# A change to a kernel

A Trainium2 kernel in Tile for eight cores. Each change is traced through the code before it is run; then its result is given, and at the end why.

## The inputs

From the reference program:

~~~python
kernel_name = 'mk_conv_preact_d2_conv_nchw128_485cb5'
~~~

The reference program's inputs, by name, type and shape, before any split over the cores:

~~~text
x: bfloat16 [16, 128, 128, 128]
L0_conv_w_in: bfloat16 [256, 128]
L0_conv_b_in: bfloat16 [256]
L0_conv_kg_w1: bfloat16 [256, 256]
L0_conv_kg_b1: bfloat16 [256]
L0_conv_kg_w2: bfloat16 [2304, 256]
L0_conv_kg_b2: bfloat16 [2304]
L0_conv_w_out: bfloat16 [128, 256]
L0_conv_b_out: bfloat16 [128]
L1_conv_freq_mask: bfloat16 [1, 128, 1, 1]
L1_conv_amp_w: bfloat16 [128, 128]
L1_conv_amp_b: bfloat16 [128]
L1_conv_phase_w: bfloat16 [128, 128]
L1_conv_phase_b: bfloat16 [128]
~~~

## The kernel

This version passes the check below.

~~~python
import numpy as np
from concourse import mybir, bass
from concourse.libnrt import PhysicalAddress, get_dma_mask_from_physical
from concourse.replica_groups import logical_to_physical_core_id
BF = mybir.dt.bfloat16
F32 = mybir.dt.float32
AF = mybir.ActivationFunctionType
ALU = mybir.AluOpType
AX = mybir.AxisListType
ET = mybir.EngineType
NI, C, HID, NT = 16, 128, 256, 9
RPC, W = 16, 128
PX = RPC * W
NB, NU = 2, 12
GN_EPS = 1e-5
ALL8 = [list(range(8))]
BATCHES = [(0, 2), (2, 5), (5, 10), (10, 16)]
RING = 10
def input_shard_spec():
    return {}
def _constants():
    k = np.arange(128)
    ang = 2 * np.pi * (((k[:, None] + 64) * k[None, :]) % 128) / 128
    p1 = np.cos(ang).astype(np.float32)
    q1 = np.sin(ang).astype(np.float32)
    grp = (k[:, None] // 4 == k[None, :] // 4).astype(np.float32) / (32.0 * RPC * W)
    eye = np.eye(128, dtype=np.float32)
    base = np.stack([p1, q1, grp, eye], 1)
    border = np.zeros((8, 128, 4 * 8 + 252), np.float32)
    mask = np.zeros((8, 128, 2), np.float32)
    for r in range(8):
        mask[r, :, 0] = float(r > 0)
        mask[r, :, 1] = float(r < 7)
        for dy in range(3):
            for dx in range(3):
                t = dy * 3 + dx
                def val(h, w):
                    hh, ww = 16 * r + h + dy - 1, w + dx - 1
                    return 0.0 if (0 <= hh < 128 and 0 <= ww < 128) else -1.0
                for h in range(16):
                    for j, w in enumerate((0, 127)):
                        border[r, t, (h // 8) * 16 + (h % 2) * 8 + (h % 8 // 2) * 2 + j] = val(h, w) * (1 - 2 * (h % 2))
                for w in range(1, 127):
                    border[r, t, 32 + w - 1] = val(0, w)
                    border[r, t, 158 + w - 1] = -val(15, w)
    return base, border, mask
def kernel(tc, ins, outs):
    nc = tc.nc
    ins = {k: v[tuple(slice(None) for _ in v.shape)] for k, v in ins.items()}
    x, out = ins["x"], outs[0]
    base_np, border_np, mask_np = _constants()
    base_d = nc.inline_tensor(base_np, name="cbase")
    border_d = nc.inline_tensor(border_np, name="cborder")
    mask_d = nc.inline_tensor(mask_np, name="cmask")
    pid = nc.partition_id()
    from contextlib import ExitStack
    with ExitStack() as es:
        P = lambda name, bufs, **kw: es.enter_context(tc.tile_pool(name=name, bufs=bufs, **kw))
        cp = P("const", 1)
        wk = P("work", 2)
        sm = P("small", 2)
        pc = P("pc", 5, space=bass.MemoryType.PSUM)
        po = P("po", 2, space=bass.MemoryType.PSUM)
        ps = P("ps", 1, space=bass.MemoryType.PSUM)
        dp = P("dram", 1, space=bass.MemoryType.DRAM)
        def small(shape, dt, name, tag=None, bufs=None):
            kw = {} if bufs is None else {"bufs": bufs}
            return sm.tile(shape, dt, name=name, tag=tag or name, **kw)
        def psmall(name):
            return ps.tile([128, 512], F32, name=name, tag="ps")
        E_TOP, E_BOT = ((pid + 7) % 8) * RPC + RPC - 1, ((pid + 1) % 8) * RPC
        xt = {}
        def load_x(i, eng, halo=True):
            xt[i] = cp.tile([128, 18, W], BF, name=f"x{i}", tag="xr", bufs=RING)
            eng.dma_start(out=xt[i][:, 1:17, :], in_=x[i, :, bass.ds(pid * RPC, RPC), :])
            if halo:
                load_halo(i, eng)
        def load_halo(i, eng):
            eng.dma_start(out=xt[i][:, 0, :], in_=x[i, :, bass.ds(E_TOP, 1), :].rearrange("c h w -> c (h w)"))
            eng.dma_start(out=xt[i][:, 17, :], in_=x[i, :, bass.ds(E_BOT, 1), :].rearrange("c h w -> c (h w)"))
        def where(i):
            for bi, (a, b) in enumerate(BATCHES):
                if a <= i < b:
                    return bi, i - a
        lst = [small([128, b - a, 3], F32, f"lst{a}", tag=f"lst{a}", bufs=1) for a, b in BATCHES]
        def xflat(i):
            return xt[i][:, 1:17, :].rearrange("p h w -> p (h w)")
        def stat_sum(i):
            bi, j = where(i)
            junk = wk.tile([128, PX], BF, name=f"jk{i}", tag="e")[:] if i < 2 else xflat(i)
            nc.vector.tensor_scalar(out=junk, in0=xflat(i), scalar1=1.0, scalar2=0.0, op0=ALU.mult, op1=ALU.add, accum_out=lst[bi][:, j, 0:1])
        def stat_sq(i, k, dve=False):
            bi, j = where(i)
            v = xflat(i)[:, k * 1024:(k + 1) * 1024]
            acc_ = lst[bi][:, j, 1 + k:2 + k]
            if dve:
                junk = wk.tile([128, PX], BF, name=f"jk{i}_{k}", tag="e")
                nc.vector.scalar_tensor_tensor(out=junk[:, 0:1024], in0=v, scalar=1.0, in1=v, op0=ALU.mult, op1=ALU.mult, accum_out=acc_)
            else:
                junk = wk.tile([128, 1024], BF, name=f"ja{i}_{k}", tag="jq", bufs=1)
                nc.scalar.activation(out=junk[:], in_=v, func=AF.Square, accum_out=acc_)
        batch_ev = {}
        def batch_exchange(bi):
            a, b = BATCHES[bi]
            n = b - a
            every = small([128, 8, n, 3], F32, f"ev_b{bi}", tag="ev", bufs=1)
            with tc.collective(replica_groups=ALL8, shared_outs=[every[:]], sems=1) as cc:
                cc.remote_dma_broadcast_einops(every[:].rearrange("p r n k -> p r (n k)"), lst[bi][:].rearrange("p n k -> p (n k)"), remote_sem=cc.sems[0], repeat="R p f -> S p R f")
                cc.wait_inc(cc.sems[0], 16, acquire=[every[:]])
            batch_ev[bi] = every
        I32 = mybir.dt.int32
        clock = [0]
        due = {}
        chains = []
        def defer(k, f):
            due.setdefault(clock[0] + k, []).append(f)
        def run_slot(fs):
            clock[0] += 1
            for f in due.pop(clock[0], []):
                f()
            for f in fs:
                f()
        def tick():
            while chains:
                if next(chains[0], "end") != "end":
                    return
                chains.pop(0)
        def finish_chains():
            while chains:
                tick()
        def drain():
            while due:
                run_slot(())
            finish_chains()
        def rsqrt_of_var(y, g0, g1, name, n):
            v = small([128, n, 1], F32, f"v_{name}", tag=f"v{n}")
            t = small([128, n, 1], F32, f"rt_{name}", tag=f"rt{n}")
            nc.vector.tensor_tensor(out=v[:], in0=g0, in1=g0, op=ALU.mult)
            yield
            nc.vector.tensor_tensor(out=v[:], in0=g1, in1=v[:], op=ALU.subtract)
            yield
            nc.vector.tensor_scalar(out=v[:], in0=v[:], scalar1=0.0, scalar2=GN_EPS, op0=ALU.max, op1=ALU.add)
            yield
            nc.vector.tensor_scalar(out=t[:].bitcast(I32), in0=v[:].bitcast(I32), scalar1=1, scalar2=None, op0=ALU.logical_shift_right)
            yield
            nc.vector.tensor_scalar(out=y[:].bitcast(I32), in0=t[:].bitcast(I32), scalar1=-1.0, scalar2=float(0x5F3759DF), op0=ALU.mult, op1=ALU.add)
            yield
            for _ in range(3):
                nc.vector.tensor_tensor(out=t[:], in0=y[:], in1=y[:], op=ALU.mult)
                yield
                nc.vector.scalar_tensor_tensor(out=t[:], in0=t[:], scalar=-0.5, in1=v[:], op0=ALU.mult, op1=ALU.mult)
                yield
                nc.vector.scalar_tensor_tensor(out=y[:], in0=t[:], scalar=1.5, in1=y[:], op0=ALU.add, op1=ALU.mult)
                yield
        man = es.enter_context(tc.manual_schedule(engines={ET.PE, ET.Activation, ET.DVE, ET.Pool, ET.SP}))
        load_x(0, nc.sync, halo=False)
        load_x(1, nc.sync, halo=False)
        base = cp.tile([128, 4, 128], F32, name="base")
        nc.scalar.dma_start(out=base[:], in_=base_d[:, :, :])
        win = wk.tile([128, 2, C], BF, name="win", tag="yb0")
        nc.scalar.dma_start(out=win[:], in_=ins["L0_conv_w_in"].rearrange("(h o) c -> o h c", h=2))
        w1 = wk.tile([128, 2, HID], BF, name="w1", tag="yb0")
        nc.scalar.dma_start(out=w1[:], in_=ins["L0_conv_kg_w1"].rearrange("(h o) c -> o h c", h=2))
        w2 = []
        for h in range(2):
            w2.append(wk.tile([128, NT, HID], BF, name=f"w2_{h}", tag="wt"))
            nc.gpsimd.dma_start(out=w2[h][:], in_=ins["L0_conv_kg_w2"].rearrange("(h o t) j -> o h t j", h=2, t=NT)[:, h])
        vec = cp.tile([128, 8], BF, name="vec")
        for j, (nm, n) in enumerate([("L0_conv_b_in", 2), ("L0_conv_kg_b1", 2)]):
            nc.scalar.dma_start(out=vec[:, 2 * j:2 * j + 2], in_=ins[nm].rearrange("(h p) -> p h", h=2))
        binr = cp.tile([16, HID], BF, name="binr")
        nc.gpsimd.dma_start(out=binr[:], in_=ins["L0_conv_b_in"].rearrange("(a n) -> a n", a=1).broadcast_to((16, HID)))
        def load_b2(name, eng):
            t = small([16, 2304], BF, f"b2r_{name}", tag="bk", bufs=1)
            eng.dma_start(out=t[:], in_=ins["L0_conv_kg_b2"].rearrange("(a n) -> a n", a=1).broadcast_to((16, 2304)))
            return t
        b2r0 = load_b2("b0", nc.gpsimd)
        load_halo(0, nc.sync)
        border_f = wk.tile([128, 284], F32, name="border_f", tag="x1", bufs=3)
        nc.sync.dma_start(out=border_f[:], in_=border_d[bass.ds(pid, 1), :, :].rearrange("a p f -> p (a f)"))
        mask = cp.tile([128, 2], F32, name="mask")
        nc.sync.dma_start(out=mask[:], in_=mask_d[bass.ds(pid, 1), :, :].rearrange("a p f -> p (a f)"))
        for j, nm in enumerate(["L0_conv_b_out", "L1_conv_amp_b", "L1_conv_phase_b"]):
            nc.sync.dma_start(out=vec[:, 4 + j:5 + j], in_=ins[nm].rearrange("(p a) -> p a", a=1))
        nc.sync.dma_start(out=vec[:, 7:8], in_=ins["L1_conv_freq_mask"].rearrange("a c b d -> c (a b d)"))
        wout = wk.tile([128, 2, HID], BF, name="wout", tag="x1", bufs=3)
        nc.sync.dma_start(out=wout[:, 0, :], in_=ins["L0_conv_w_out"])
        nc.sync.dma_start(out=wout[:, 1, 0:128], in_=ins["L1_conv_amp_w"])
        nc.sync.dma_start(out=wout[:, 1, 128:256], in_=ins["L1_conv_phase_w"])
        ones = cp.tile([128, 128], BF, name="ones")
        nc.vector.memset(ones[:], 1.0)
        warm = small([128, 1], F32, "warm", bufs=1)
        nc.scalar.activation(out=warm[:], in_=ones[:, 0:1], func=AF.Mish)
        bkT = [cp.tile([128, HID], BF, name=f"bkT{j}") for j in range(3)]
        for j in range(3):
            nc.vector.memset(bkT[j][:], 0.0)
        identb = cp.tile([128, 128], BF, name="identb")
        nc.vector.tensor_copy(out=identb[:], in_=base[:, 3, :])
        def transpose_blocks(dst, blocks, name, eng):
            pt = pc.tile([128, 4, 128], BF, name=name, tag="pc")
            n = len(blocks)
            for j in range(n):
                nc.tensor.transpose(pt[:, j, :], blocks[j], identb[:])
            if eng is nc.scalar:
                nc.scalar.copy(out=dst, in_=pt[:, 0:n, :])
            else:
                nc.vector.tensor_copy(out=dst, in_=pt[:, 0:n, :])
        winT = cp.tile([128, 2, 128], BF, name="winT")
        w1T = cp.tile([128, 4, 128], BF, name="w1T")
        w2T = cp.tile([128, 36, 128], BF, name="w2T")
        woutT = cp.tile([128, 2, 128], BF, name="woutT")
        stat_sum(0)
        stat_sq(0, 0)
        transpose_blocks(winT[:], [win[:, h, :] for h in range(2)], "twin", nc.vector)
        transpose_blocks(w1T[:], [w1[:, oh, jh * 128:(jh + 1) * 128] for jh in range(2) for oh in range(2)], "tw1", nc.vector)
        stat_sq(0, 1)
        stat_sum(1)
        stat_sq(1, 0)
        stat_sq(1, 1, dve=True)
        batch_exchange(0)
        for i in range(2, 5):
            load_x(i, nc.gpsimd)
        load_halo(1, nc.gpsimd)
        w2b = [w2[h][:, t, jh * 128:(jh + 1) * 128] for h in range(2) for jh in range(2) for t in range(NT)]
        for g in range(9):
            transpose_blocks(w2T[:, 4 * g:4 * g + 4, :], w2b[4 * g:4 * g + 4], f"tw2{g}", nc.scalar)
        w2v = w2T[:].rearrange("p (h jh t) o -> p jh t h o", jh=2, t=NT)
        vf = cp.tile([128, 8], F32, name="vf")
        nc.vector.tensor_copy(out=vf[:], in_=vec[:])
        border = cp.tile([128, 284], BF, name="border")
        nc.vector.tensor_copy(out=border[:], in_=border_f[:])
        s_all = cp.tile([128, NI], F32, name="s_all")
        kd = {bi: dp.tile([b - a, NU, HID], BF, name=f"kd{a}") for bi, (a, b) in enumerate(BATCHES) if bi}
        bkd = {bi: dp.tile([b - a, NT, HID], BF, name=f"bkd{a}") for bi, (a, b) in enumerate(BATCHES) if bi}
        bps = {}
        def hidden(bi):
            a, b = BATCHES[bi]
            n = b - a
            nm = f"b{bi}"
            every = batch_ev[bi]
            pg = psmall(f"pg_{nm}")
            nc.tensor.matmul(pg[:, 0:24 * n], lhsT=base[:, 2, :], rhs=every[:].rearrange("p r n k -> p (r n k)"), start=True, stop=True)
            red = small([128, n, 1], F32, f"red_{nm}", tag=f"red{n}")
            nc.vector.tensor_reduce(out=red[:, :, 0], in_=every[:, :, :, 0].rearrange("p r n -> p n r"), axis=AX.X, op=ALU.add)
            g = small([128, n, 3], F32, f"g_{nm}", tag=f"g{n}")
            nc.vector.tensor_reduce(out=g[:], in_=pg[:, 0:24 * n].rearrange("p (r n k) -> p n k r", r=8, k=3), axis=AX.X, op=ALU.add)
            nc.vector.tensor_tensor(out=g[:, :, 1:2], in0=g[:, :, 1:2], in1=g[:, :, 2:3], op=ALU.add)
            s = small([128, n, 1], F32, f"s_{nm}", tag=f"s{n}")
            if bi == 0:
                for _ in rsqrt_of_var(s, g[:, :, 0:1], g[:, :, 1:2], nm, n):
                    pass
            else:
                chains.append(rsqrt_of_var(s, g[:, :, 0:1], g[:, :, 1:2], nm, n))
                for _ in range(3):
                    yield
                finish_chains()
            zf = small([128, n, 1], F32, f"zf_{nm}", tag=f"zf{n}")
            nc.vector.scalar_tensor_tensor(out=zf[:], in0=red[:], scalar=1.0 / (8 * PX), in1=g[:, :, 0:1], op0=ALU.mult, op1=ALU.subtract)
            z = small([128, n, 1], BF, f"z_{nm}", tag=f"z{n}")
            nc.vector.tensor_tensor(out=z[:], in0=zf[:], in1=s[:], op=ALU.mult)
            yield
            pp = psmall(f"pp_{nm}")
            for h in range(2):
                nc.tensor.matmul(pp[:, h * n:(h + 1) * n], lhsT=winT[:, h, :], rhs=z[:, :, 0], start=True, stop=True)
            pooled = small([128, 2, n], BF, f"pl_{nm}", tag=f"pl{n}")
            for h in range(2):
                nc.vector.tensor_scalar(out=pooled[:, h, :], in0=pp[:, h * n:(h + 1) * n], scalar1=vf[:, h:h + 1], scalar2=None, op0=ALU.add)
            zm = small([128, n, 1], BF, f"zm_{nm}", tag=f"zm{n}")
            nc.vector.scalar_tensor_tensor(out=zm[:], in0=g[:, :, 0:1], scalar=-1.0, in1=s[:], op0=ALU.mult, op1=ALU.mult)
            nc.vector.tensor_copy(out=s_all[:, a:b], in_=s[:, :, 0])
            yield
            ph = psmall(f"ph_{nm}")
            for oh in range(2):
                for jh in range(2):
                    nc.tensor.matmul(ph[:, oh * n:(oh + 1) * n], lhsT=w1T[:, jh * 2 + oh, :], rhs=pooled[:, jh, :], start=(jh == 0), stop=(jh == 1))
            yield ph, zm
        def shifted_bias(bi, zm):
            n = BATCHES[bi][1] - BATCHES[bi][0]
            pb = psmall(f"pb_b{bi}")
            nc.tensor.matmul(pb[0:n, 0:HID], lhsT=zm[:, :, 0], rhs=winT[:].rearrange("p h o -> p (h o)"), start=True, stop=True)
            bp = small([16, HID], BF, f"bp_b{bi}", tag="bp", bufs=1)
            nc.vector.tensor_tensor(out=bp[0:n, :], in0=pb[0:n, 0:HID], in1=binr[0:n, :], op=ALU.add)
            bps[bi] = bp
        def batch(bi):
            a, b = BATCHES[bi]
            n = b - a
            nm = f"b{bi}"
            for r in hidden(bi):
                if r is None:
                    yield
            ph, zm = r
            hcx = small([128, 2, n], BF, f"hcx_{nm}", tag=f"hcx{n}")
            for h in range(2):
                nc.vector.tensor_scalar(out=hcx[:, h, :], in0=ph[:, h * n:(h + 1) * n], scalar1=vf[:, 2 + h:3 + h], scalar2=0.0, op0=ALU.add, op1=ALU.max)
            b2r = load_b2(nm, nc.gpsimd)
            yield
            shifted_bias(bi, zm)
            yield
            ksb = small([16, NU, HID], BF, f"ksb_{nm}", tag="ksb", bufs=1)
            b2v = b2r[:].rearrange("p (o t) -> p t o", t=NT)
            for t0 in range(0, NT, 2):
                nt = min(2, NT - t0)
                pk = psmall(f"pk_{nm}_{t0}")
                for jh in range(2):
                    nc.tensor.matmul(pk[0:n, 0:nt * HID], lhsT=hcx[:, jh, :], rhs=w2v[:, jh, t0:t0 + nt], start=(jh == 0), stop=(jh == 1))
                o = t0 if t0 < 6 else t0 + 3
                nc.vector.tensor_tensor(out=ksb[0:n, o:o + nt, :], in0=pk[0:n, 0:nt * HID].rearrange("p (t o) -> p t o", t=nt), in1=b2v[0:n, t0:t0 + nt, :], op=ALU.add)
                yield
            bk = small([16, NT, HID], BF, f"bk_{nm}", tag="bk", bufs=1)
            for q, o in enumerate((0, 3, 9)):
                nc.vector.tensor_tensor(out=bk[0:n, 3 * q:3 * q + 3], in0=ksb[0:n, o:o + 3], in1=bps[bi][0:n, :].rearrange("p (a o) -> p a o", a=1).broadcast_to((n, 3, HID)), op=ALU.mult)
                yield
            nc.sync.dma_start(out=bkd[bi][:], in_=bk[0:n, :, :])
            winograd(ksb[0:n], nm)
            nc.sync.dma_start(out=kd[bi][:], in_=ksb[0:n])
            yield
        def winograd(k, nm):
            n = k.shape[0]
            e02 = small([128, 3, HID], BF, f"e02_{nm}", tag="e02", bufs=1)
            nc.vector.tensor_tensor(out=e02[0:n], in0=k[:, 0:3], in1=k[:, 9:12], op=ALU.add)
            nc.vector.tensor_tensor(out=k[:, 6:9], in0=e02[0:n], in1=k[:, 3:6], op=ALU.subtract)
            nc.vector.tensor_tensor(out=k[:, 3:6], in0=e02[0:n], in1=k[:, 3:6], op=ALU.add)
            nc.vector.tensor_scalar(out=k[:, 3:9], in0=k[:, 3:9], scalar1=0.5, scalar2=None, op0=ALU.mult)
        kbs = {}
        b2d = b2r0[0:1, :].rearrange("p (o t) -> p t o", t=NT)
        def kernel_bias(pts, k, t0, nt):
            nc.tensor.matmul(pts[k][:, 0:nt * HID], lhsT=ones[0:1, :], rhs=b2d[:, t0:t0 + nt, :], start=True, stop=False)
        def direct(i, hb, pts=None, tap_engines="vvvvv"):
            kb = kbs[i] = wk.tile([128, NU, HID], BF, name=f"kb{i}", tag="kb", bufs=1)
            for k, t0 in enumerate(range(0, NT, 2)):
                nt = min(2, NT - t0)
                if pts is None:
                    pt = psmall(f"pk{i}_{t0}")
                    kernel_bias([pt], 0, t0, nt)
                else:
                    pt = pts[k]
                for jh in range(2):
                    nc.tensor.matmul(pt[:, 0:nt * HID], lhsT=hb[:, jh, :], rhs=w2v[:, jh, t0:t0 + nt], start=False, stop=(jh == 1))
                o = t0 if t0 < 6 else t0 + 3
                src = pt[:, 0:nt * HID].rearrange("p (t o) -> p t o", t=nt)
                if tap_engines[k] == "v":
                    nc.vector.tensor_copy(out=kb[:, o:o + nt], in_=src)
                else:
                    nc.scalar.copy(out=kb[:, o:o + nt], in_=src)
                yield
            bk = small([16, NT, HID], BF, f"bk{i}", tag="ksb", bufs=1)
            bpv = bps[0][0:2, :].rearrange("p (a o) -> p a o", a=1).broadcast_to((2, 3, HID))
            for o in (0, 3, 9):
                nc.vector.tensor_tensor(out=bk[0:2, min(o, 6):min(o, 6) + 3, :], in0=kb[0:2, o:o + 3], in1=bpv, op=ALU.mult)
                if i:
                    yield
            nc.sync.dma_start(out=bkT[i][0:NT, :], in_=bk[i:i + 1, :, :])
            winograd(kb[:], f"d{i}")
            yield
            if i == 0:
                weight_tensor(0)
            yield
        wts, biases = {}, {}
        def load_kernels(i):
            bi, j = where(i)
            kbs[i] = wk.tile([128, NU, HID], BF, name=f"kb{i}", tag="kb", bufs=1)
            nc.gpsimd.dma_start(out=kbs[i][:], in_=kd[bi][j:j + 1].broadcast_to((128, NU, HID)))
            nc.gpsimd.dma_start(out=bkT[i % 3][0:NT, :], in_=bkd[bi][j])
        def weight_tensor(i):
            kb = kbs[i]
            ws = wk.tile([128, HID], BF, name=f"ws{i}", tag="ws")
            nc.vector.tensor_scalar(out=ws[:], in0=winT[:].rearrange("p h o -> p (h o)"), scalar1=s_all[:, i:i + 1], scalar2=None, op0=ALU.mult)
            wt = wts[i] = wk.tile([128, NU, HID], BF, name=f"wt{i}", tag="wt")
            eng = nc.vector if i in (0, 1, 2, 3, 5, 6, 10) else nc.gpsimd
            for sl in ((slice(0, 128), slice(128, 256)) if i == 0 else (slice(0, 256),)):
                eng.tensor_tensor(out=wt[:, :, sl], in0=kb[:, :, sl], in1=ws[:, sl].rearrange("p (a o) -> p a o", a=1).broadcast_to((128, NU, sl.stop - sl.start)), op=ALU.mult)
        def weight_bias(i):
            pbias = psmall(f"pbias{i}")
            for h in range(2):
                nc.tensor.matmul(pbias[:, h:h + 1], lhsT=bkT[i % 3][:, h * 128:(h + 1) * 128], rhs=ones[:, 0:1], start=True, stop=True)
            bias = biases[i] = small([128, 2], F32, f"bias{i}", tag="bias")
            nc.vector.tensor_copy(out=bias[:], in_=pbias[:, 0:2])
        ds = {}
        def xform_tiles(i):
            if i not in ds:
                ds[i] = (wk.tile([128, 16, W], BF, name=f"e{i}", tag="e"), wk.tile([128, 2, 8, W], BF, name=f"d{i}", tag="d"))
        def xform_e(i, half):
            xform_tiles(i)
            if half == 0:
                nc.vector.tensor_scalar(out=xt[i][:, 0, :], in0=xt[i][:, 0, :], scalar1=mask[:, 0:1], scalar2=None, op0=ALU.mult)
            else:
                nc.vector.tensor_scalar(out=xt[i][:, 17, :], in0=xt[i][:, 17, :], scalar1=mask[:, 1:2], scalar2=None, op0=ALU.mult)
            a = 8 * half
            nc.vector.tensor_tensor(out=ds[i][0][:, a:a + 8, :], in0=xt[i][:, a:a + 8, :], in1=xt[i][:, a + 2:a + 10, :], op=ALU.subtract)
        def xform_d(i, u, eng):
            xform_tiles(i)
            eng.tensor_tensor(out=ds[i][1][:, u], in0=xt[i][:, 2:17:2, :], in1=xt[i][:, 1:16:2, :], op=ALU.subtract if u else ALU.add)
        hs = {}
        pend = []
        def flush_mish():
            while pend:
                i, b, h, yb = pend.pop()
                nc.scalar.activation(out=yb[:], in_=yb[:], func=AF.Mish, bias=biases[i][:, h:h + 1], scale=1.0)
                hs[i, b, h] = yb
        def output_row(yb, u, pt, sd):
            if u == 0:
                nc.vector.tensor_tensor(out=yb[:, 0:8:2, :], in0=pt[:], in1=sd[u][:], op=ALU.add)
            else:
                nc.vector.tensor_tensor(out=yb[:, 1:8:2, :], in0=sd[u][:], in1=pt[:], op=ALU.subtract)
            tick()
        def conv(i, b, h, fill=()):
            wt, (de, d12) = wts[i], ds[i]
            rows = {0: de[:, 8 * b:8 * b + 8:2, :], 3: de[:, 8 * b + 1:8 * b + 8:2, :], 1: d12[:, 0, 4 * b:4 * b + 4, :], 2: d12[:, 1, 4 * b:4 * b + 4, :]}
            hsl = slice(h * 128, (h + 1) * 128)
            yb = wk.tile([128, 8, W], BF, name=f"yb{i}_{b}_{h}", tag=f"yb{h}")
            bkt = bkT[i % 3][:, hsl]
            m = {}
            for n, u in enumerate((1, 2, 0, 3)):
                pt = pc.tile([128, 4, W], F32, name=f"pc{i}_{b}_{h}_{u}", tag="pc")
                last = 2 if u in (1, 2) else None
                for k, dx in enumerate((1, 0, 2)):
                    lo, hi = max(0, 1 - dx), W - max(0, dx - 1)
                    nc.tensor.matmul(pt[:, :, lo:hi], lhsT=wt[:, u * 3 + dx, hsl], rhs=rows[u][:, :, lo + dx - 1:hi + dx - 1], start=(k == 0), stop=(k == last))
                if u in (1, 2):
                    m[u] = wk.tile([128, 4, W], BF, name=f"m{i}_{b}_{h}_{u}", tag=f"m{u}")
                    nc.scalar.copy(out=m[u][:], in_=pt[:])
                else:
                    par = 0 if u == 0 else 1
                    if u == 0 and b == 0:
                        nc.tensor.matmul(pt[:, 0, 1:W - 1], lhsT=bkt, rhs=border[:, 32:158], start=False, stop=False)
                    if u == 3 and b == NB - 1:
                        nc.tensor.matmul(pt[:, 3, 1:W - 1], lhsT=bkt, rhs=border[:, 158:284], start=False, stop=False)
                    nc.tensor.matmul(pt[:, :, 0:W:W - 1], lhsT=bkt, rhs=border[:, b * 16 + par * 8:b * 16 + par * 8 + 8].rearrange("p (a b) -> p a b", a=4), start=False, stop=True)
                    defer(1, lambda u=u, pt=pt: output_row(yb, u, pt, sd))
                if u == 0:
                    flush_mish()
                    sd = {0: wk.tile([128, 4, W], BF, name=f"s{i}_{b}_{h}", tag="s"), 3: wk.tile([128, 4, W], BF, name=f"t{i}_{b}_{h}", tag="t")}
                    nc.vector.tensor_tensor(out=sd[0][:], in0=m[1][:], in1=m[2][:], op=ALU.add)
                    tick()
                    nc.vector.tensor_tensor(out=sd[3][:], in0=m[1][:], in1=m[2][:], op=ALU.subtract)
                    tick()
                run_slot(fill[n])
            pend.append((i, b, h, yb))
        x1s, acc = {}, {}
        def outproj(i, b, j):
            if b == 0 and j == 0:
                x1s[i] = wk.tile([128, PX], BF, name=f"x1_{i}", tag="x1", bufs=3)
                acc[i] = small([128, 2, 4], F32, f"acc{i}", tag="acc", bufs=4)
            q = 2 * b + j
            pt = po.tile([128, 512], F32, name=f"po{i}_{q}", tag="po")
            for h in range(2):
                nc.tensor.matmul(pt[:], lhsT=woutT[:, h, :], rhs=hs[i, b, h][:].rearrange("p a b -> p (a b)")[:, j * 512:(j + 1) * 512], start=(h == 0), stop=(h == 1))
            x1 = x1s[i][:, q * 512:(q + 1) * 512]
            def residual():
                nc.vector.scalar_tensor_tensor(out=x1, in0=pt[:], scalar=vf[:, 4:5], in1=xt[i][:, 1 + 4 * q:5 + 4 * q, :].rearrange("p a b -> p (a b)"), op0=ALU.add, op1=ALU.add, accum_out=acc[i][:, 0, q:q + 1])
                tick()
            def square():
                junk = wk.tile([128, 512], BF, name=f"jq{i}_{q}", tag="jq", bufs=1)
                nc.scalar.activation(out=junk[:], in_=x1, func=AF.Square, accum_out=acc[i][:, 1, q:q + 1])
            defer(1, residual)
            defer(2, square)
        evs = {}
        class Gather:
            def __init__(self, i):
                self.i = i
                self.every = small([128, 8, 2, 4], F32, f"evg{i}", tag="evg", bufs=3)
                self.cm = tc.collective(replica_groups=ALL8, shared_outs=[self.every[:]], sems=1)
                self.cc = self.cm.__enter__()
            def run(self):
                cc, i, every = self.cc, self.i, self.every
                cc.remote_dma_broadcast_einops(every[:].rearrange("p r k q -> p r (k q)"), acc[i][:].rearrange("p k q -> p (k q)"), remote_sem=cc.sems[0], repeat="R p f -> S p R f")
                cc.wait_inc(cc.sems[0], 16, acquire=[every[:]])
                evs[i] = every
                self.cm.__exit__(None, None, None)
        class Output:
            def __init__(self, j):
                self.j, self.np = j, 4
                self.rv = [wk.tile([128, 7, PX // 2], BF, name=f"rv{j}_{b}", tag="recv", bufs=3) for b in range(NB)]
                self.cm = tc.collective(replica_groups=ALL8, shared_outs=[t[:] for t in self.rv], sems=self.np, stream="out", alternate_barrier_sems=True)
                self.cc = self.cm.__enter__()
            def send(self, y):
                cc, rv, j, n = self.cc, self.rv, self.j, self.np
                w = PX // n
                piece = lambda b: rv[b * w // (PX // 2)][:, :, b * w % (PX // 2):b * w % (PX // 2) + w]
                for arm in tc.SwitchCoreId([ET.Pool, ET.SP], n=128):
                    r = arm.logical % 8
                    if r == 0:
                        cc.wait_entry_barrier(synchronizes=[t[:] for t in rv])
                        nc.sync.dma_start(out=out[j, :, 0:RPC, :].rearrange("c h w -> c (h w)"), in_=y[:])
                        for b in range(n):
                            cc.wait_inc(cc.sems[b], 7 * 8, acquire=[piece(b)])
                            o = out[j, :, RPC:128, :].rearrange("c (r h) w -> c r (h w)", r=7)[:, :, b * w:(b + 1) * w]
                            nc.sync.dma_start(out=o, in_=piece(b))
                    else:
                        tgt = logical_to_physical_core_id(arm.logical - r, arm.pa.node_id)
                        pa = PhysicalAddress.from_phys(tgt, node_id=arm.pa.node_id)
                        m = get_dma_mask_from_physical(arm.pa.phys, tgt)
                        bits = [b for b in range(16) if m >> b & 1][:8]
                        for b in range(n):
                            cc.remote_dma(piece(b)[:, r - 1, :], y[:, b * w:(b + 1) * w], remote_sem=cc.sems[b], pid=pa.pnc, routing_id=pa.rid, dma_engine_mask=sum(1 << b for b in bits))
                self.cm.__exit__(None, None, None)
        l1 = {}
        def prep_chain(i):
            pg = psmall(f"pg_g{i}")
            nc.tensor.matmul(pg[:, 0:64], lhsT=base[:, 2, :], rhs=evs[i][:].rearrange("p r k q -> p (r k q)"), start=True, stop=True)
            g = small([128, 1, 2], F32, f"gg{i}", tag="gg")
            nc.vector.tensor_reduce(out=g[:, 0, :], in_=pg[:, 0:64].rearrange("p (r k q) -> p k r q", r=8, k=2), axis=AX.XY, op=ALU.add)
            s = small([128, 1, 1], F32, f"sg{i}", tag="s1")
            yield
            yield from rsqrt_of_var(s, g[:, :, 0:1], g[:, :, 1:2], f"g{i}", 1)
            sm_ = small([128, 1], F32, f"smn{i}", tag="smn")
            nc.vector.tensor_tensor(out=sm_[:], in0=s[:, 0, :], in1=g[:, 0, 0:1], op=ALU.mult)
            yield
            m1 = small([128, 128], BF, f"m1_{i}", tag="m1")
            nc.vector.tensor_scalar(out=m1[:], in0=mT[:], scalar1=s[:, 0, :], scalar2=None, op0=ALU.mult)
            l1[i] = (m1, sm_)
        def prep1(i):
            chains.append(prep_chain(i))
        def prep2(i):
            finish_chains()
            m1, sm_ = l1[i]
            pb = psmall(f"pb1_{i}")
            nc.tensor.matmul(pb[:, 0:1], lhsT=mT[:], rhs=sm_[:], start=True, stop=True)
            b1 = small([128, 1], F32, f"b1_{i}", tag="b1")
            l1[i] = (m1, b1)
            defer(1, lambda: nc.vector.tensor_tensor(out=b1[:], in0=c1[:], in1=pb[:, 0:1], op=ALU.subtract))
        def layer1(i, q):
            m1, b1 = l1[i]
            x1 = x1s[i][:, q * 512:(q + 1) * 512]
            pt = po.tile([128, 512], F32, name=f"pl{i}_{q}", tag="po")
            nc.tensor.matmul(pt[:], lhsT=m1[:], rhs=x1, start=True, stop=True)
            r = wk.tile([128, 512], BF, name=f"r{i}_{q}", tag="r")
            def add():
                nc.vector.tensor_tensor(out=x1, in0=r[:], in1=x1, op=ALU.add)
                tick()
            defer(1, lambda: nc.scalar.activation(out=r[:], in_=pt[:], func=AF.Relu, bias=b1[:], scale=1.0))
            defer(2, add)
        mT = cp.tile([128, 128], F32, name="mT")
        c1 = cp.tile([128, 1], F32, name="c1")
        def static_l1():
            awpf = wk.tile([128, 4, 128], F32, name="awpf", tag="x1", bufs=3)
            nc.vector.tensor_copy(out=awpf[:, 0:2, :], in_=wout[:, 1, :].rearrange("p (a n) -> p a n", a=2))
            t1 = awpf[:, 2:4, :]
            transpose_blocks(woutT[:], [wout[:, 0, h * 128:(h + 1) * 128] for h in range(2)], "twout", nc.vector)
            yield
            pm = psmall("pm1")
            for a in range(2):
                nc.tensor.matmul(pm[:, a * 128:(a + 1) * 128], lhsT=awpf[:, a, :], rhs=base[:, a, :], start=True, stop=True)
            nc.vector.tensor_scalar(out=t1.rearrange("p a n -> p (a n)"), in0=pm[:, 0:256], scalar1=vf[:, 7:8], scalar2=1.0 / 128, op0=ALU.mult, op1=ALU.mult)
            yield
            pm = psmall("pm2")
            for a in range(2):
                nc.tensor.matmul(pm[:, 0:128], lhsT=base[:, a, :], rhs=t1[:, a, :], start=(a == 0), stop=(a == 1))
            nc.vector.tensor_copy(out=mT[:], in_=pm[:, 0:128])
            abpb = cp.tile([128, 2], F32, name="abpb")
            nc.vector.tensor_scalar(out=abpb[:, 0:1], in0=vf[:, 5:6], scalar1=1.0 / 128, scalar2=None, op0=ALU.mult)
            nc.vector.tensor_scalar(out=abpb[:, 1:2], in0=vf[:, 6:7], scalar1=-1.0 / 128, scalar2=None, op0=ALU.mult)
            yield
            pm = psmall("pm3")
            for a in range(2):
                nc.tensor.matmul(pm[:, 0:1], lhsT=base[:, a, :], rhs=abpb[:, a:a + 1], start=(a == 0), stop=(a == 1))
            nc.vector.tensor_copy(out=c1[:], in_=pm[:, 0:1])
            yield
        F = lambda f, *a: (lambda: f(*a))
        xform_d(0, 0, nc.vector)
        xform_d(0, 1, nc.vector)
        xform_e(0, 0)
        xform_e(0, 1)
        pts = [pc.tile([128, 512], F32, name=f"pk0_{k}", tag="pc") for k in range(5)]
        for k, t0 in enumerate(range(0, NT, 2)):
            kernel_bias(pts, k, t0, min(2, NT - t0))
        for i in range(2, 5):
            for k in range(2):
                stat_sq(i, k)
        for r in hidden(0):
            pass
        ph, zm = r
        hb = []
        for img in range(2):
            hb.append(cp.tile([128, 2, 128], BF, name=f"hb{img}"))
            for h in range(2):
                nc.vector.tensor_scalar(out=hb[img][:, h, :], in0=ph[:, 2 * h + img:2 * h + img + 1].broadcast_to((128, 128)), scalar1=vf[:, 2 + h:3 + h], scalar2=0.0, op0=ALU.add, op1=ALU.max)
        shifted_bias(0, zm)
        d0 = direct(0, hb[0], pts, "vsvsv")
        for _ in range(5):
            next(d0)
        for _ in d0:
            pass
        for i in range(2, 5):
            stat_sum(i)
        gathers = {}
        def open_stats(i):
            gathers[i] = Gather(i)
        def exchange_stats(i):
            gathers[i].run()
        def send(i):
            Output(i).send(x1s[i])
        from collections import defaultdict
        plan = [defaultdict(list) for _ in range(NI)]
        def put(i, s, *fs):
            if i < NI:
                plan[i][s].extend(fs)
        def put_steps(i, s, make, n):
            box = []
            def step():
                if not box:
                    box.append(make())
                next(box[0], None)
            for k in range(n):
                put(i + (s + k) // 16, (s + k) % 16, step)
            return i + (s + n) // 16, (s + n) % 16
        def put_stat(i, s, j):
            put(i, s, F(stat_sum, j), F(stat_sq, j, 0))
            put(i, s + 1, F(stat_sq, j, 1))
        put(0, 0, F(batch_exchange, 1))
        put(0, 0, lambda: [load_x(j, nc.sync) for j in range(5, 8)])
        put(1, 0, lambda: [load_x(j, nc.sync) for j in range(8, 10)])
        put(0, 3, F(weight_bias, 0))
        put_steps(0, 2, lambda: direct(1, hb[1], None, "sssss"), 10)
        put_steps(0, 6, static_l1, 4)
        put(0, 12, F(weight_tensor, 1))
        put(0, 14, F(weight_bias, 1))
        li, ls = put_steps(0, 6, lambda: batch(1), 17)
        put(1, 8, F(load_kernels, 2))
        put(1, 15, F(weight_tensor, 2), F(weight_bias, 2), F(load_kernels, 3))
        put_stat(0, 14, 5)
        put_stat(1, 2, 6)
        put_stat(1, 6, 7)
        put_stat(1, 13, 8)
        put_stat(2, 2, 9)
        put_steps(2, 15, lambda: batch(2), 17)
        put(3, 15, F(load_kernels, 5))
        put_stat(4, 2, 10)
        put_stat(4, 10, 11)
        put_stat(5, 2, 12)
        put_stat(5, 10, 13)
        put_stat(6, 2, 14)
        put_stat(7, 2, 15)
        put_steps(7, 15, lambda: batch(3), 17)
        put(8, 15, F(load_kernels, 10))
        for i in range(NI):
            p = i - 1
            if i > 0:
                put(i, 4, F(outproj, p, 1, 0))
                put(i, 5, F(outproj, p, 1, 1))
            if i > 1:
                put(i, 3, F(prep2, i - 2))
                for k, s in enumerate((6, 7, 8, 9)):
                    put(i, s, F(layer1, i - 2, k))
            if i > 0:
                put(i, 8, F(exchange_stats, p))
                i > 1 and put(i, 12, F(send, i - 2))
                put(i, 15, F(prep1, p))
            if i == 2:
                put(i, 12, F(batch_exchange, 2))
            if i == 7:
                put(i, 12, F(batch_exchange, 3))
            if i + 1 < NI:
                put(i, 8, F(xform_d, i + 1, 0, nc.gpsimd), F(xform_d, i + 1, 1, nc.gpsimd))
                put(i, 10, F(xform_e, i + 1, 0))
                put(i, 13, F(xform_e, i + 1, 1))
            put(i, 12, F(open_stats, i))
            put(i, 12, F(outproj, i, 0, 0))
            put(i, 13, F(outproj, i, 0, 1))
            if 1 <= i and i + 9 < NI:
                put(i, 13, F(load_x, i + 9, nc.sync))
            if i in (2, 4, 5, 9):
                put(i, 5, F(weight_tensor, i + 1))
                put(i, 6, F(weight_bias, i + 1))
            elif 2 <= i < NI - 1:
                put(i, 0, F(weight_tensor, i + 1))
                put(i, 1, F(weight_bias, i + 1))
            if 1 < i and i + 2 < NI and i not in (3, 8):
                put(i, 8, F(load_kernels, i + 2))
        for i in range(NI):
            for k, (b, h) in enumerate(((0, 0), (0, 1), (1, 0), (1, 1))):
                conv(i, b, h, [plan[i][4 * k + n] for n in range(4)])
        p = NI - 1
        run_slot(())
        prep2(p - 1)
        flush_mish()
        outproj(p, 1, 0)
        outproj(p, 1, 1)
        run_slot(())
        run_slot(())
        exchange_stats(p)
        for q in range(4):
            layer1(p - 1, q)
            run_slot(())
        drain()
        send(p - 1)
        prep1(p)
        finish_chains()
        prep2(p)
        drain()
        for q in range(4):
            layer1(p, q)
            run_slot(())
        drain()
        send(p)
~~~

## The check

Each version is built for the chip and then run in the instruction-level simulator with its race detector on. The run must end, and the outputs must be finite and agree with the reference within bounds. A version can fail by a data race, a semaphore race, a deadlock, NaN or inf, wrong values, a read of memory that it has not written, or a refusal by the build. The simulator fills memory that was never written with NaN and refuses most reads of bytes that still belong to an earlier tile. Tile gives a tile its slot at its first write; tiles of one tag take their slots in the order in which the code first writes them, while other ready work may be reordered; a deadlock over slots is found when the kernel is built.

## Change 1, to the kernel above

~~~diff
--- before.py
+++ after.py
@@ -373,7 +373,7 @@
             pbias = psmall(f"pbias{i}")
             for h in range(2):
                 nc.tensor.matmul(pbias[:, h:h + 1], lhsT=bkT[i % 3][:, h * 128:(h + 1) * 128], rhs=ones[:, 0:1], start=True, stop=True)
-            bias = biases[i] = small([128, 2], F32, f"bias{i}", tag="bias")
+            bias = biases[i] = small([128, 2], F32, f"bias{i}", tag="bias", bufs=4)
             nc.vector.tensor_copy(out=bias[:], in_=pbias[:, 0:2])
         ds = {}
         def xform_tiles(i):
@@ -506,7 +506,7 @@
             sm_ = small([128, 1], F32, f"smn{i}", tag="smn")
             nc.vector.tensor_tensor(out=sm_[:], in0=s[:, 0, :], in1=g[:, 0, 0:1], op=ALU.mult)
             yield
-            m1 = small([128, 128], BF, f"m1_{i}", tag="m1")
+            m1 = small([128, 128], BF, f"m1_{i}", tag="m1", bufs=3)
             nc.vector.tensor_scalar(out=m1[:], in0=mT[:], scalar1=s[:, 0, :], scalar2=None, op0=ALU.mult)
             l1[i] = (m1, sm_)
         def prep1(i):
@@ -516,15 +516,15 @@
             m1, sm_ = l1[i]
             pb = psmall(f"pb1_{i}")
             nc.tensor.matmul(pb[:, 0:1], lhsT=mT[:], rhs=sm_[:], start=True, stop=True)
-            b1 = small([128, 1], F32, f"b1_{i}", tag="b1")
+            b1 = small([128, 1], F32, f"b1_{i}", tag="b1", bufs=3)
             l1[i] = (m1, b1)
-            defer(1, lambda: nc.vector.tensor_tensor(out=b1[:], in0=c1[:], in1=pb[:, 0:1], op=ALU.subtract))
+            nc.vector.tensor_tensor(out=b1[:], in0=c1[:], in1=pb[:, 0:1], op=ALU.subtract)
         def layer1(i, q):
             m1, b1 = l1[i]
             x1 = x1s[i][:, q * 512:(q + 1) * 512]
             pt = po.tile([128, 512], F32, name=f"pl{i}_{q}", tag="po")
             nc.tensor.matmul(pt[:], lhsT=m1[:], rhs=x1, start=True, stop=True)
-            r = wk.tile([128, 512], BF, name=f"r{i}_{q}", tag="r")
+            r = wk.tile([128, 512], BF, name=f"r{i}_{q}", tag="r", bufs=3)
             def add():
                 nc.vector.tensor_tensor(out=x1, in0=r[:], in1=x1, op=ALU.add)
                 tick()
@@ -623,50 +623,50 @@
         put_stat(1, 6, 7)
         put_stat(1, 13, 8)
         put_stat(2, 2, 9)
-        put_steps(2, 15, lambda: batch(2), 17)
-        put(3, 15, F(load_kernels, 5))
+        put_steps(3, 1, lambda: batch(2), 17)
+        put(4, 1, F(load_kernels, 5))
         put_stat(4, 2, 10)
         put_stat(4, 10, 11)
         put_stat(5, 2, 12)
         put_stat(5, 10, 13)
         put_stat(6, 2, 14)
         put_stat(7, 2, 15)
-        put_steps(7, 15, lambda: batch(3), 17)
-        put(8, 15, F(load_kernels, 10))
+        put_steps(8, 1, lambda: batch(3), 17)
+        put(9, 1, F(load_kernels, 10))
         for i in range(NI):
             p = i - 1
             if i > 0:
                 put(i, 4, F(outproj, p, 1, 0))
                 put(i, 5, F(outproj, p, 1, 1))
             if i > 1:
-                put(i, 3, F(prep2, i - 2))
-                for k, s in enumerate((6, 7, 8, 9)):
+                put(i, 6, F(prep2, i - 2))
+                for k, s in enumerate((8, 9, 10, 11)):
                     put(i, s, F(layer1, i - 2, k))
             if i > 0:
                 put(i, 8, F(exchange_stats, p))
-                i > 1 and put(i, 12, F(send, i - 2))
-                put(i, 15, F(prep1, p))
+                i > 1 and put(i, 14, F(send, i - 2))
+                put(i, 13, F(prep1, p))
             if i == 2:
-                put(i, 12, F(batch_exchange, 2))
+                put(i, 14, F(batch_exchange, 2))
             if i == 7:
-                put(i, 12, F(batch_exchange, 3))
+                put(i, 14, F(batch_exchange, 3))
             if i + 1 < NI:
                 put(i, 8, F(xform_d, i + 1, 0, nc.gpsimd), F(xform_d, i + 1, 1, nc.gpsimd))
                 put(i, 10, F(xform_e, i + 1, 0))
                 put(i, 13, F(xform_e, i + 1, 1))
-            put(i, 12, F(open_stats, i))
+            put(i, 14, F(open_stats, i))
             put(i, 12, F(outproj, i, 0, 0))
             put(i, 13, F(outproj, i, 0, 1))
             if 1 <= i and i + 9 < NI:
                 put(i, 13, F(load_x, i + 9, nc.sync))
             if i in (2, 4, 5, 9):
-                put(i, 5, F(weight_tensor, i + 1))
-                put(i, 6, F(weight_bias, i + 1))
+                put(i, 11 if i in (4, 9) else 5, F(weight_tensor, i + 1))
+                put(i, 12 if i in (4, 9) else 6, F(weight_bias, i + 1))
             elif 2 <= i < NI - 1:
                 put(i, 0, F(weight_tensor, i + 1))
                 put(i, 1, F(weight_bias, i + 1))
             if 1 < i and i + 2 < NI and i not in (3, 8):
-                put(i, 8, F(load_kernels, i + 2))
+                put(i, 12 if i in (4, 9) else 8, F(load_kernels, i + 2))
         for i in range(NI):
             for k, (b, h) in enumerate(((0, 0), (0, 1), (1, 0), (1, 1))):
                 conv(i, b, h, [plan[i][4 * k + n] for n in range(4)])
~~~

### Trace

1. The hunks, in order. Notation: i.s is slot s (0 to 15) of image i.
 - `bias`, `m1`, `b1` in pool `small`: tag depths 2 to 4, 2 to 3 and 2 to 3.
 - `prep2`: the `b1` subtraction is emitted at once instead of through `defer(1, ...)`; it touches the single PSUM slot of tag `ps`.
 - `r` in pool `work`: depth 2 to 3.
 - `batch(2)` moves from 2.15 to 3.1, `load_kernels(5)` from 3.15 to 4.1, `batch(3)` from 7.15 to 8.1, `load_kernels(10)` from 8.15 to 9.1.
 - `prep2` 3 to 6, `layer1` 6–9 to 8–11, `send` 12 to 14, `prep1` 15 to 13, `batch_exchange(2)`/`(3)` 12 to 14, `open_stats` 12 to 14.
 - For i = 4 and 9: `weight_tensor` 5 to 11, `weight_bias` 6 to 12, `load_kernels(i+2)` 8 to 12.

2. Space and tags. `r` adds 1024 B, `m1` adds 256 B, `bias` and `b1` under 200 B. Rough total: `const` about 64,300 B (the ring is 46,080), `work` about 110,600 B (`recv` 43,008; `wt` 12,288; `x1` 12,288), `small` about 19,000 B. That is near 194,000 B, well under the about 208 KiB that the Trainium skill's SBUF page leaves usable. Each retagged tile has one site in its pool; the `m1` of `work` (`tag=f"m{u}"`) belongs to another pool. PSUM depths do not change: 5 + 2 + 1 = 8 banks.

3. `prep2`. Could the immediate subtraction tie up DVE and PE? `pb` is written by `nc.tensor.matmul(pb[:, 0:1], lhsT=mT[:], rhs=sm_[:]...)`, then read on DVE. DVE at slot 6 waits for PE up to slot 6. PE's convolution tile there needs a `pc` slot from five tiles back, whose reader was emitted at least three slots earlier (`defer(1, ...output_row...)`, or the ACT copy at once). No cycle. The `ps` slot is now closed inside the call, whereas before it stayed open for a slot. `b1` is written at i.6 and first read by the relu at i.9; `l1[i] = (m1, b1)` is set before `layer1` at i.8.

4. Other users of the one `ps` slot: could a chain's `pg` appear between another tile's write and read? The chain emits `pg` from `tick`, which runs in `output_row`, `conv`, `residual`, `add` and `finish_chains`. `weight_bias`, each `batch` step, `static_l1` and `direct` write and read their `psmall` tile without a tick between. In `hidden`, `finish_chains()` comes after `pg` was reduced and before `pp`. `prep2` calls it before `pb`. Closed.

5. `batch(2)` counted: `hidden` yields 3 + 1 + 1 = 5; the `load_b2` step makes 6, `shifted_bias` 7, the five `t0` trips 12, the three `bk` trips 15, the last 16. Step 16 falls on 3.1 + 15 = 4.0 and emits the writes to `bkd[2]` and `kd[2]`. The 17th call, at 4.1, ends the generator; `load_kernels(5)` was put after it in the same list. So the DRAM read follows the write in code order and Tile tracks it. `batch(3)`: writes at 9.0, `load_kernels(10)` at 9.1. Its input exists: `put_stat(7, 2, 15)` ends at 7.3, exchange 7.14, `hidden` 8.1. For bi = 2: the stats of image 9 end at 2.3, exchange 2.14, `hidden` 3.1.

6. `kb` has one slot. Is any `kb` overwritten before its consumer is emitted? kb4 loads at 2.8 and is read at 3.0; kb5 loads at 4.1 and is read at 4.11; kb6 loads at 4.12 and is read at 5.5; kb7 loads at 5.8. kb9 loads at 7.8, read 8.0; kb10 loads 9.1, read 9.11; kb11 loads 9.12, read 10.0. Had `load_kernels(6)` stayed at 4.8, it would have preceded the read of kb5; the diff moves it to 12 for precisely i = 4 and 9.

7. `bkT[i % 3]`: load 5 writes index 2 at 4.1, last used by conv 2 in image 2 and by nothing in image 4 before `weight_bias(5)` at 4.12. Load 6 writes index 0 at 4.12 after conv 3. Load 10 writes index 1 at 9.1 after conv 7; load 11 writes index 2 at 9.12 after conv 8. `weight_bias(10)` at 9.12 reads index 1. `s_all[:, 5:10]` is written at 3.5 and read at 4.11. `wt5`, written at 4.11, takes the slot of `wt3`, done in image 3, and conv 5 reads it from 5.0.

8. Chains. `exchange_stats(p)` at i.8 sets `evs[p]`; `prep1(p)` at i.13 appends; `prep2(p)` at (i+1).6 finishes what remains. At 3.1 the batch chain queues behind `prep_chain(1)`; `hidden` calls `finish_chains()` at 3.4, which drains both before `s` is read. Scratch tags differ (`v1` against `v5`), so they share no slot. `smn` at depth 2: the earlier `sm_` is read at i.6, before the next is written from i.13 on.

9. `send` against `layer1`. The q = 3 call is at i.11: relu at 12, `add` at 13 (due work runs first), `send(i-2)` at 14. The last trip, i = 15, behaves the same: `send(13)` at 15.14. So the complete `x1` is sent. The tag `x1` has three slots: x1_3 is first written by the residual at 3.13 and takes the slot of x1_0, sent at 2.14; x1_1 and x1_2 hold the others. No sender comes after its successor's write.

10. `po`, two slots: outproj at 4 and 5, `layer1` 8–11, outproj at 12 and 13, one tile a slot, each read one slot later by due work emitted first. `r`: written at +1, read at +2, three slots.

11. Collectives. Does any order among them change? Slot 14 still runs `send`, then `batch_exchange`, then `open_stats`. Gather(i-1) closes at i.8 and Gather(i) opens at i.14, so `batch_exchange(2)` at 2.14 finds none open. The order on every core stays send, exchange, open, then the next exchange, and one code serves all eight cores. `load_x(i+9)` at 13 now precedes the send on SP: it waits for the residual of x_{i-1} at i.6, which waits on nothing from that send.

12. Could core 0's SP block the `kd` write in a cycle? At 4.0 it sits behind `wait_inc(cc.sems[b], 7 * 8, ...)` of send(1), emitted at 3.14. Peers reach that send from gather(1), run at 2.8, and gather(2), run at 3.8, both emitted earlier on core 0. Nothing later on core 0 is needed. Closed.

13. Tail: `prep2(14)` finishes the chain appended at 15.13; `b1` is emitted before `layer1(14, q)`. `gathers[15]` opens at 15.14 and runs after the two `run_slot(())`. `prep2(15)` likewise writes `b1` before the last `layer1`.

14. Weighing. Every moved producer still precedes its consumer. The riskiest access is the load of kb5/kb10 through the one-slot tag `kb`; it closes with `put(i, 12 if i in (4, 9) else 8, F(load_kernels, i + 2))` placed after `weight_tensor` at 11. The insides of the collective builder are not printed, but its calls keep their order. The forecast is a pass.

Verdict before the run: it passes the check (chance of passing: 90 in 100).

### Result

The version passed the check.

## Why change 1 passed

A near version deadlocked:

~~~text
concourse.bass_interp.DeadlockException: Deadlock detected!
Tile pbias3_1035 (needed by I-1036, InstMatmult from kernel.py::375) is waiting for a slot of tag 'ps' of pool 'ps' (bufs=1); all of that tag's slots are held by pb1_0_1032.
If the tiles on a line above must be live at the same time, raise bufs= for their tag or give some of them another tag.
Core 0, ins I-1037, InstMatmult from kernel.py::375 deadlocked waiting for instruction I-1036, InstMatmult from kernel.py::375 to start in instruction I-1037
Core 0, ins I-1039, InstTensorCopy from kernel.py::377 deadlocked waiting for instruction I-1037, InstMatmult from kernel.py::375 to complete in instruction I-1039
[cut]
~~~

From that version to this one:

~~~diff
--- before.py
+++ after.py
@@ -519,5 +519,5 @@
             b1 = small([128, 1], F32, f"b1_{i}", tag="b1", bufs=3)
             l1[i] = (m1, b1)
-            defer(1, lambda: nc.vector.tensor_tensor(out=b1[:], in0=c1[:], in1=pb[:, 0:1], op=ALU.subtract))
+            nc.vector.tensor_tensor(out=b1[:], in0=c1[:], in1=pb[:, 0:1], op=ALU.subtract)
         def layer1(i, q):
             m1, b1 = l1[i]
~~~

The tightest place is slot 6 of image 2. There the plan runs `put(i, 6, F(prep2, i - 2))` and then, in the same list, `weight_bias(3)`. Both take a tile of tag `ps`, and `ps = P("ps", 1, ...)` gives that tag one slot.

In this version `prep2` emits the read of `pb` at once: `nc.vector.tensor_tensor(out=b1[:], in0=c1[:], in1=pb[:, 0:1], ...)`. The slot can therefore be released before `pbias3` needs it.

The near version put that read behind `defer(1, ...)`, so it was emitted in slot 7, after `weight_bias(3)`. The message says the rest: `pbias3_1035` waits for a slot of `ps`, held by `pb1_0_1032`, and the copy I-1039 waits for I-1037. The read that would free `pb1_0` comes after that copy on the same engine, under `tc.manual_schedule`, so the cycle closes.

The rule comes from the code and the message: with one slot, under `tc.manual_schedule`, a tile's last read must be emitted before any instruction on the same engine that depends on the next tile of that tag. In the first kernel the `defer` was harmless because `prep2` ran in slot 3. The due work of slot 4 ran before that slot's new calls, and from image 2 on `weight_bias` ran in slot 6 or 1.

On a chip. No chip run of this version is shown, and a pass in the simulator leaves that open.

The trace in hindsight. The forecast was right. Steps 3 and 4 decided it: the `ps` slot "is now closed inside the call", and the other users write and read their tile without a tick between. The trace did not name the pair that meets at slot 6 (images 2 and 5), and step 14 ranked `kb` as riskiest instead.

Step 2 is false in "`work` about 110,600 B": the tags sum to 112,640 B, which puts the total near 196,000 B, still under the limit.

Step 12 is false in "it sits behind `wait_inc(...)`": that call holds no engine by default; the output DMA that reads `piece(b)` waits.

Step 14's doubt about unprinted collective code is settled for this simulator run only.

To carry over. When a call that uses a one-slot PSUM tag moves to another slot of the plan, check which other users of that tag share the new slot, and whether the tile's last read is emitted before them or deferred past them.
